# A change to a kernel

A Trainium2 kernel in raw Bass. Each change is traced through the code before it is run; then its result is given, and at the end why.

## The inputs

The reference program's inputs, by name, type and shape:

~~~text
x: float32 [6250, 256]
src: int32 [100000]
dst: int32 [100000]
edge_attr_256: float32 [100000, 256]
edge_attr_64: float32 [100000, 64]
edge_weight: float32 [100000]
L0_gnn_W: float32 [256, 256]
L0_gnn_att_src: float32 [4, 64]
L0_gnn_att_dst: float32 [4, 64]
L0_gnn_bias: float32 [256]
L0_gnn_prelu_a: float32 [1]
L1_gnn_W1: float32 [256, 256]
L1_gnn_b1: float32 [256]
L1_gnn_W2: float32 [256, 256]
L1_gnn_b2: float32 [256]
L1_gnn_gamma: float32 [256]
L1_gnn_beta: float32 [256]
L2_gnn_W: float32 [256, 256]
L2_gnn_b: float32 [256]
L3_gnn_Wq: float32 [256, 256]
L3_gnn_bq: float32 [256]
L3_gnn_Wk: float32 [256, 256]
L3_gnn_bk: float32 [256]
L3_gnn_Wv: float32 [256, 256]
L3_gnn_bv: float32 [256]
L3_gnn_We: float32 [64, 32]
L3_gnn_be: float32 [32]
L3_gnn_Wo: float32 [256, 256]
L3_gnn_bo: float32 [256]
L3_gnn_ln1_g: float32 [256]
L3_gnn_ln1_b: float32 [256]
L3_gnn_ln2_g: float32 [256]
L3_gnn_ln2_b: float32 [256]
L3_gnn_W1: float32 [256, 1024]
L3_gnn_b1: float32 [1024]
L3_gnn_W2: float32 [1024, 256]
L3_gnn_b2: float32 [256]
L3_gnn_alpha: float32 [1]
L3_gnn_beta: float32 [1]
~~~

## The kernel

This version passes the check below. Parts that the changes do not touch are left out, as marked.

~~~python
import numpy as np
from contextlib import ExitStack, contextmanager
import concourse.bass as bass
from concourse import mybir
F32 = mybir.dt.float32
I32 = mybir.dt.int32
BF16 = mybir.dt.bfloat16
ALU = mybir.AluOpType
ACT = mybir.ActivationFunctionType
AX = mybir.AxisListType
P = 128
N = 6250
E = 100000
D = 256
# ... lines 15 to 19 left out
GROUP = 4
RING = 4
STEPS = -(-(EDGE_TILES + NODE_TILES - 1) // (GROUP * RING)) * GROUP * RING
# ... lines 23 to 31 left out
BIG = 1.0e30
# ... lines 33 to 36 left out
    def sem(name):
        held.append(nc.alloc_semaphore(name=name))
        return held[-1]
# ... lines 40 to 44 left out
    def __init__(self, eng, sem, base=0):
        self.eng, self.sem, self.base, self.n = eng, sem, base, 0
    def tick(self, ins):
        ins.then_inc(self.sem, 1)
        self.n += 1
        return ins
# ... lines 51 to 69 left out
def one_ahead(eng, nc, table, top, ahead, now, depth=1):
    def one_pass(it, last):
        steps = None
        if table is not None:
            steps = load_indices(nc, eng, table, it * (RING * GROUP), RING * GROUP, top)
# ... lines 75 to 95 left out
    def sb(name, shape, dt=F32):
        return ctx.enter_context(nc.sbuf_tensor(name, shape, dt))
    def dram(name, shape, dt=F32):
        return nc.dram_tensor(name, shape, dt, kind="Internal").ap()
    k.lane = sb("lane", [P, 1])
    k.iota = sb("iota", [P, P])
    k.ident = sb("ident", [P, P])
# ... lines 103 to 112 left out
    k.psum = ctx.enter_context(nc.psum_tensor("psum", [P, 8, 512], F32))
# ... lines 114 to 152 left out
def transpose_pair(pe, psum_bank, rows, ident, halves=2):
# ... lines 154 to 158 left out
def prepare(nc, k, src, dst, weight, gcn_bias, x, w, att_src, att_dst, bias):
    with ExitStack() as ctx:
        def sb(name, shape, dt=F32):
            return ctx.enter_context(nc.sbuf_tensor(name, shape, dt))
        sem = ctx.enter_context(semaphores(nc))
# ... lines 164 to 195 left out
        link = sb("p_link", [1, 4, STEPS])
# ... lines 197 to 251 left out
        def _(pool):
# ... lines 253 to 265 left out
            pool.dma_start(k.rows_link.rearrange("(o a) s -> o a s", o=1), link[:]).then_inc(tables_stored, 16)
# ... lines 267 to 275 left out
        def _(act):
            act.dma_start(bias_row[:], gcn_bias.partition_broadcast(P)).then_inc(bias_landed, 16)
            act.wait_ge(bias_landed, 16)
            for half in k.gcn[1].rearrange("(h t p) d -> h p t d", h=2, p=P):
                act.dma_start(half, bias_row[:].unsqueeze(1).to_broadcast([P, NT // 2, D])).then_inc(table_out, 16)
            act.wait_ge(zeroed, 1)
            for table in k.gcn[2:]:
                for half in table.rearrange("(h t p) d -> h p t d", h=2, p=P):
                    act.dma_start(half, zero[:].unsqueeze(1).to_broadcast([P, NT // 2, D])).then_inc(table_out, 16)
# ... lines 285 to 424 left out
        def _(pe):
# ... lines 426 to 469 left out
            for it in passes(pe, NODE_PASSES):
                for b in range(PAIRS):
# ... lines 472 to 474 left out
                    transpose_pair(pe, k.psum[:, TURN_BANK + b % BANKS], xin[b], k.ident[:]).then_inc(turned, 1)
# ... lines 476 to 484 left out
def gat_edges(nc, k):
    H = 4
    SB = P // H
# ... lines 488 to 490 left out
    W = D + 2 * H + 1
    T = SB + 1
    NADD = SB + 2
    SETUP = 5
    with ExitStack() as ctx:
        def sb(name, shape, dt=F32):
            return ctx.enter_context(nc.sbuf_tensor(name, shape, dt))
        sem = ctx.enter_context(semaphores(nc))
        idx = [sb(f"e0_idx{u}", [P, SB], I32) for u in range(2)]
        rows = [sb(f"e0_rows{u}", [P, SB, W]) for u in range(2)]
# ... lines 501 to 506 left out
        far = [sb(f"e0_far{u}", [1, 2, H, T]) for u in range(2)]
        logit = sb("e0_logit", [P, H, SB])
        local = sb("e0_local", [P, P])
        links = sb("e0_links", [1, 2, H, SB])
        step_down = sb("e0_step_down", [1, H])
# ... lines 512 to 515 left out
        scale = sb("e0_scale", [P, H])
# ... lines 517 to 531 left out
        def _(sp):
            sp.wait_ge(cleared, SETUP)
            for it in ends_apart(sp, ROUNDS):
                for u in range(2):
# ... lines 536 to 540 left out
                    for a in range(2):
                        at = n * SB if a == 0 else (STEPS - SB) - n * SB
                        for to, row, lo in ((join, a, 1), (gap, 2 + a, 0)):
                            sp.dma_start(to[u][0:1, a, :, lo:lo + SB],
                                         k.rows_link[row:row + 1, bass.ds(at, SB)].unsqueeze(1)
                                         .to_broadcast([1, H, SB])).then_inc(tables_landed[u], 16)
# ... lines 547 to 566 left out
        def _(act):
            for u in range(2):
                act.copy(idx[u][:], k.src_idx[:, u * SB:(u + 1) * SB]).then_inc(idx_ready, 1)
            def weigh(n, u, q):
                for s in range(q * GROUP, (q + 1) * GROUP):
                    for h in range(H // 2, H):
                        at = slice(h * (D // H), (h + 1) * (D // H))
                        ins = act.activation(rows[u][:, s, at], rows[u][:, s, at], ACT.Copy,
                                             scale=rows[u][:, s, D + h:D + h + 1])
                ins.then_inc(half_weighed, 1)
            for it in ends_apart(act, ROUNDS):
                for u in range(2):
                    n = it * 2 + u
                    start = isinstance(it, int) and it == 0 and u == 0
                    for q in range(GB):
                        if not start:
                            if q == 0:
                                act.wait_ge(weight_ready, 2 * n)
# ... lines 585 to 588 left out
                        if q == 5:
                            act.wait_ge(step_ready, n + 1)
                            act.activation(shrink[:], step_down[:], ACT.Exp).then_inc(shrink_ready, 1)
                    act.wait_ge(arg_ready, n + 1)
                    act.activation(k.psum[:, WEIGHT, 0:P], logit[:].rearrange("p h s -> p (h s)"), ACT.Exp
                                   ).then_inc(weight_ready, 1)
                    act.activation(by_step(rows[u][:, :, D:D + H]), logit[:], ACT.Exp).then_inc(weight_ready, 1)
            act.wait_ge(weight_ready, 2 * BLOCKS)
# ... lines 597 to 599 left out
        def _(pe):
# ... lines 601 to 613 left out
            def add_up(n, u, q):
# ... lines 615 to 617 left out
                for s in range(GROUP):
                    pe.wait_ge(added, n * NADD + q * GROUP + s + (3 if q else 1))
# ... lines 620 to 625 left out
            for it in ends_apart(pe, ROUNDS):
                for u in range(2):
# ... lines 628 to 630 left out
                    for q in range(GB):
# ... lines 632 to 637 left out
                        if q == 4:
                            pe.wait_ge(local_ready, n + 1)
                            pe.matmul(k.psum[0:1, TURN, P:2 * P], local[:, P - 1:P], k.ident[:], start=True, stop=True)
                            pe.matmul(k.psum[0:1, TURN, 2 * P:3 * P], local[:, 0:1], k.anti[:], start=True, stop=True
                                      ).then_inc(ends_ready, 1)
                            pe.transpose(k.psum[:, BACK, 0:P], local[:], k.ident[:])
# ... lines 644 to 658 left out
        def _(dve):
            OPS = 13
            dve.sem_inc(spread_ready, RING)
            dve.sem_inc(added, GROUP)
# ... lines 663 to 665 left out
            for u in range(2):
                setup.tick(dve.memset(join[u][:], -BIG))
                setup.tick(dve.memset(far[u][:], -BIG))
            setup.wait()
            assert setup.n == SETUP
            dve.wait_ge(half_cleared, 1)
            def spread_group(n, u, q):
# ... lines 673 to 675 left out
                if q == 0:
                    dve.tensor_scalar(first[u][:], drow[0][:, 0:1], k.lane[:, 0:1], None, ALU.is_equal)
                dve.tensor_scalar(spread[q % 2][:], drow[q % RING][:], k.lane[:, 0:1], None, ALU.is_equal
# ... lines 679 to 684 left out
            def weigh(n, u, q):
                if q == 0:
                    dve.wait_ge(weight_ready, 2 * n + 2)
                at = slice(q * GROUP, (q + 1) * GROUP)
                w = k.psum[:, WEIGHT, 0:P].rearrange("p (h s) -> p s h", h=H)[:, at, 0:H // 2]
                half = rows[u][:, at, 0:D // 2].rearrange("p s (h c) -> p s h c", h=H // 2)
                dve.tensor_tensor(half, half, w.unsqueeze(3).to_broadcast([P, GROUP, H // 2, D // H]), ALU.mult
                                  ).then_inc(weighed, 1)
            def rescale(n, j):
                at = k.acc[:, bass.ds(j, 1), :].rearrange("p o w -> p (o w)")
                dve.wait_ge(added, n * NADD + GROUP)
                dve.tensor_tensor(at[:, 0:D].rearrange("p (h c) -> p h c", h=H),
                                  at[:, 0:D].rearrange("p (h c) -> p h c", h=H),
                                  scale[:].unsqueeze(2).to_broadcast([P, H, D // H]), ALU.mult).then_inc(added, 1)
                dve.tensor_tensor(at[:, D:D + H], at[:, D:D + H], scale[:], ALU.mult).then_inc(added, 1)
            def add_group(n, q, js):
                for s in range(GROUP):
                    st = q * GROUP + s
                    dve.wait_ge(summed, n * SB + st + 1 + 2 * SB)
                    dve.wait_ge(added, n * NADD + 2 + st + GROUP)
                    at = k.acc[:, bass.ds(js[st % 16], 1), :].rearrange("p o w -> p (o w)")
                    dve.tensor_tensor(at, at, k.psum[:, s, 0:W], ALU.add).then_inc(added, 1)
# ... lines 707 to 716 left out
            def local_max(n, it, u, ch):
                dve.wait_ge(turned, n + 1)
                dve.wait_ge(tables_landed[u], (it + 1) * (16 * (H + 4)))
                ch.then(dve.tensor_tensor_scan(local[:], stop[u][:, 0:P], k.psum[:, TURN, 0:P], -BIG,
                                               ALU.add, ALU.max))
                dve.tensor_tensor_scan(local[:, ::-1], stop[u][:, P:0:-1], local[:, ::-1], -BIG, ALU.add, ALU.max
                                       ).then_inc(local_ready, 1)
            def link_steps(n, u, ch):
                dve.wait_ge(ends_ready, n + 1)
                ends = k.psum[0:1, TURN, P:3 * P].rearrange("o (a h s) -> o a h s", a=2, h=H)
                ch.tick(dve.tensor_copy(far[u][:, 0, :, 0], far[1 - u][:, 0, :, SB]))
                ch.then(dve.tensor_copy(far[u][:, :, :, 1:T], ends))
                ch.then(dve.tensor_tensor_scan(far[u][:].rearrange("o a h s -> o (a h s)"),
                                               join[u][:].rearrange("o a h s -> o (a h s)"),
                                               far[u][:].rearrange("o a h s -> o (a h s)"), -BIG, ALU.add, ALU.max))
                dve.tensor_tensor(links[:], far[u][:, :, :, 0:SB], gap[u][:], ALU.add).then_inc(links_ready, 1)
                ch.then(dve.tensor_tensor(step_down[:], far[u][:, 0, :, 0], far[u][:, 1, ::-1, SB], ALU.subtract))
                dve.tensor_scalar(step_down[:], step_down[:], 0.0, None, ALU.min).then_inc(step_ready, 1)
            def find_top(n, u, ch):
                dve.wait_ge(back_ready, n + 1)
                steps = bass.ds(n * SB, SB)
                wide = lambda t: t[:, steps].unsqueeze(1).to_broadcast([P, H, SB])
                per_head = lambda t: t.rearrange("p (h s) -> p h s", h=H)
                ch.tick(dve.tensor_tensor(reach[:, 0], per_head(k.psum[:, BACK, P:2 * P]), wide(k.first_gap), ALU.add))
                ch.tick(dve.tensor_scalar(scale[:], k.psum[:, BACK, 3 * P:3 * P + H], -1.0, first[u][:, 0:1],
# ... lines 742 to 747 left out
                dve.tensor_copy(rows[u][:, :, D + 2 * H:W], k.is_last[:, steps].unsqueeze(2))
            for q in range(GB):
                spread_group(0, 0, q)
            for it in ends_apart(dve, ROUNDS):
                for u in range(2):
# ... lines 753 to 756 left out
                    for q in range(GB):
                        if not start:
                            weigh(n - 1, 1 - u, q)
# ... lines 760 to 777 left out
                        if q == 7:
                            dve.tensor_tensor(logit[:], logit[:], top[:], ALU.subtract).then_inc(arg_ready, 1)
                            ch.then(dve.tensor_scalar(scale[:], scale[:], 1.0, None, ALU.add))
# ... lines 781 to 787 left out
            for q in range(GB):
                weigh(last, 1, q)
# ... lines 790 to 798 left out
def one_hot(dve, k, out, g):
    return dve.tensor_tensor(out[:], k.iota[:].unsqueeze(1).to_broadcast([P, GROUP, P]),
                             k.dloc[:, bass.ds(g * GROUP, GROUP)].unsqueeze(2).to_broadcast([P, GROUP, P]),
# ... lines 802 to 804 left out
def over_tiles(row, width=D):
    return row.unsqueeze(1).to_broadcast([P, 2, width])
# ... lines 807 to 823 left out
    ch.then(dve.scalar_tensor_tensor(out=shift[:], in0=mean_var[:, :, 0], scalar=-1.0, in1=std[:],
                                     op0=ALU.mult, op1=ALU.mult))
def norm_rows(act, out, value, std, shift):
    for t in range(2):
        ins = act.activation(out[:, t, :], value[:, t, :], ACT.Identity, bias=shift[:, t:t + 1], scale=std[:, t:t + 1])
    return ins
def gat_finish(nc, k, x, slope):
    H = 4
    with ExitStack() as ctx:
        def sb(name, shape, dt=F32):
            return ctx.enter_context(nc.sbuf_tensor(name, shape, dt))
        sem = ctx.enter_context(semaphores(nc))
# ... lines 836 to 859 left out
        def per_head(table, m):
            return table[:, bass.ds(2 * m, 2), :].unsqueeze(3).to_broadcast([P, 2, H, D // H])
# ... lines 862 to 877 left out
        def _(act):
            act.wait_ge(diff_ready, 1)
            act.activation(scaled[:], scaled[:], ACT.Exp)
            act.activation(own[:], own[:], ACT.Exp).then_inc(exps_ready, 1)
            act.wait_ge(coef_ready, 1)
            def weigh_own(it, b):
                m = it * PAIRS + b
                act.wait_ge(loads[b], (it + 1) * 32)
                for t in range(2):
                    for h in range(H):
                        at = slice(h * (D // H), (h + 1) * (D // H))
                        ins = act.activation(hin[b][:, t, at], hin[b][:, t, at], ACT.Copy,
                                             scale=own[:, bass.ds(2 * m + t, 1), h])
# ... lines 891 to 894 left out
            def norm(it, b):
                m = it * PAIRS + b
                act.wait_ge(scale_ready, m + 1)
                for t in range(2):
                    ins = act.activation(k.acc[:, bass.ds(2 * m + t, 1), 0:D].rearrange("p o d -> p (o d)"),
                                         y[b][:, t, :], ACT.Identity, bias=shift[b][:, t:t + 1],
                                         scale=std[b][:, t:t + 1])
# ... lines 902 to 904 left out
        def _(dve):
# ... lines 906 to 910 left out
            flag = k.acc[:, :, D + 2 * H:D + 2 * H + 1].to_broadcast([P, NT, H])
# ... lines 912 to 914 left out
            ch.then(dve.tensor_scalar(den[:], flag, -1.0, BIG, ALU.add, ALU.mult))
# ... lines 916 to 928 left out
            def weigh_sums(it, b):
# ... lines 930 to 932 left out
                for t in range(2):
                    a = scaled[:, bass.ds(2 * m + t, 1), :].rearrange("p o h -> p (o h)")
                    ch.tick(dve.tensor_tensor(
                        y[b][:, t].rearrange("p (h c) -> p h c", h=H),
                        k.acc[:, bass.ds(2 * m + t, 1), 0:D].rearrange("p o (h c) -> p (o h) c", h=H),
                        a.unsqueeze(2).to_broadcast([P, H, D // H]), ALU.mult))
# ... lines 939 to 952 left out
            def scale(it, b):
# ... lines 954 to 959 left out
            staged([(1, weigh_sums), (2, scale), (1, combine)])(dve)
def gin_edges(nc, k, src_cols, edge_attr):
# ... lines 962 to 968 left out
    with ExitStack() as ctx:
        def sb(name, shape, dt=F32):
            return ctx.enter_context(nc.sbuf_tensor(name, shape, dt))
        sem = ctx.enter_context(semaphores(nc))
        tile_src = sb("g_tile_src", [P, TILE_COLS], I32)
        idx = sb("g_idx", [P, BATCHES * BATCH * GROUP], I32)
        rows = sb("g_rows", [P, RING_TILES, D])
# ... lines 976 to 982 left out
        src_landed, slots_ready, slot_chain, idx_ready, passed, moved, added, msg_ready = (
            sem(f"g_{n}") for n in ("src_landed", "slots_ready", "slot_chain", "idx_ready", "passed", "moved", "added",
# ... lines 985 to 996 left out
        class Group:
            def __init__(self, r, h, q):
                if q >= ROUND:
                    r, h, q = r + 1, h * -1 + 1, q - ROUND
                self.r, self.q, self.g = r, q, r * ROUND + q
                self.slot = h * (ROUND * GROUP) + q * GROUP
                self.has_tiles = not isinstance(r, int) or self.g < TILE_GROUPS
                self.live = not isinstance(r, int) or self.g < GROUPS
# ... lines 1005 to 1035 left out
        def _(act):
# ... lines 1037 to 1039 left out
            def move_group(at):
                act.wait_ge(attr_landed[at.q % BATCH], (at.r * 2 + at.q // BATCH + 1) * 16)
                act.wait_ge(added, at.g + 1)
                act.copy(flat(k.psum[:, 4 + 2 * (at.q % 2):6 + 2 * (at.q % 2), :]), flat(attr[at.q % BATCH][:])
                         ).then_inc(moved, 1)
            def relu_group(at):
                act.wait_ge(added, at.g + 1 + 2)
# ... lines 1047 to 1056 left out
            for r, h in walk(act):
                for q in range(ROUND):
                    if not Group(r, h, q).live:
# ... lines 1060 to 1068 left out
        def _(dve):
            dve.sem_inc(added, 2)
# ... lines 1071 to 1081 left out
            ch.then(dve.tensor_scalar(by_group(base_at), by_group(k.step_j)[:, :, 0:1].to_broadcast([1, GROUPS, GROUP]),
# ... lines 1083 to 1089 left out
            def add_group(at):
                dve.wait_ge(gathered[at.q], (at.r + 1) * (16 * GROUP))
                dve.wait_ge(moved, at.g + 1)
                dve.tensor_tensor(tiles_of(at), flat(k.psum[:, 4 + 2 * (at.q % 2):6 + 2 * (at.q % 2), :]),
                                  tiles_of(at), ALU.add).then_inc(added, 1)
            def sum_group(at, j):
                dve.wait_ge(summed, at.g + 1 + 2)
                dve.wait_ge(stepped, at.g + 2)
                to = k.acc[:, bass.ds(j, GROUP), :]
                dve.tensor_tensor(to, to, parts[:, at.q % 2 * GROUP:at.q % 2 * GROUP + GROUP, :], ALU.add
# ... lines 1100 to 1102 left out
            for r, h in walk(dve):
                for q in range(ROUND):
                    if not Group(r, h, q).live:
                        continue
                    if Group(r, h, q + 1).live:
# ... lines 1108 to 1114 left out
        def _(pe):
            pe.sem_inc(summed, 2)
            pe.wait_ge(slots_ready, 2)
            for r, h in walk(pe):
                for q in range(ROUND):
                    at = Group(r, h, q)
                    if not at.live:
                        continue
                    if q % 2 == 0:
                        m = load_indices(nc, pe, slot_at, at.g * GROUP, 2 * GROUP, RING_TILES - 1)
                        to = load_indices(nc, pe, part_at, at.g * GROUP, 2 * GROUP, 2 * GROUP - 1)
# ... lines 1126 to 1132 left out
                    for s in range(GROUP):
                        st = q % 2 * GROUP + s
                        pe.matmul(parts[:, bass.ds(to[st], 1), :].rearrange("p o d -> p (o d)"), onehot[q % 2][:, s, :],
# ... lines 1136 to 1139 left out
def turn_pair(pe, bank, rows, ident):
    for h in range(2):
        for t in range(2):
            at = (h * 2 + t) * P
            ins = pe.transpose(bank[:, at:at + P], rows[:, t, h * P:(h + 1) * P], ident)
    return ins
def gin_nodes(nc, k, w1, b1, w2, b2, gamma, beta, w_next):
    with ExitStack() as ctx:
        def sb(name, shape, dt=F32):
            return ctx.enter_context(nc.sbuf_tensor(name, shape, dt))
        sem = ctx.enter_context(semaphores(nc))
# ... lines 1151 to 1240 left out
        def _(pe):
# ... lines 1242 to 1248 left out
            def turn_z(it, b):
                m = it * PAIRS + b
                pe.wait_ge(z_copied, m + 1)
                turn_pair(pe, k.psum[:, Z_BANK], k.acc[:, 2 * m:2 * m + 2, 0:D], k.ident[:]).then_inc(z_turned, 1)
# ... lines 1253 to 1267 left out
            def turn_out(it, b):
# ... lines 1269 to 1271 left out
                turn_pair(pe, k.psum[:, OUT_BANK], out[b], k.ident[:]).then_inc(out_turned, 1)
# ... lines 1273 to 1316 left out
def gcn_edges(nc, k, edge_feat, we):
    with ExitStack() as ctx:
        def sb(name, shape, dt=F32):
            return ctx.enter_context(nc.sbuf_tensor(name, shape, dt))
        sem = ctx.enter_context(semaphores(nc))
        away = sb("c_away", [P, STEPS])
        earlier = sb("c_earlier", [P, P])
# ... lines 1324 to 1327 left out
        before = [sb(f"c_before{b}", [P, GROUP]) for b in range(2)]
# ... lines 1329 to 1331 left out
        update = [sb(f"c_update{q}", [P, GROUP, D]) for q in range(RING)]
# ... lines 1333 to 1375 left out
        def _(dve):
# ... lines 1377 to 1380 left out
            ch.then(dve.tensor_scalar(earlier[:], k.iota[:], k.lane[:, 0:1], None, ALU.is_lt))
            ch.then(dve.tensor_scalar(away[:], away[:], k.lane[:, 0:1], None, ALU.add))
# ... lines 1383 to 1485 left out
def gcn_nodes(nc, k, gamma, beta, wq, wk, wv, bqkv):
    with ExitStack() as ctx:
        def sb(name, shape, dt=F32):
            return ctx.enter_context(nc.sbuf_tensor(name, shape, dt))
        sem = ctx.enter_context(semaphores(nc))
# ... lines 1491 to 1575 left out
        def _(pe):
# ... lines 1577 to 1589 left out
            def turn_xn(it, b):
# ... lines 1591 to 1593 left out
                turn_pair(pe, k.psum[:, b % BANKS], xn[b], k.ident[:]).then_inc(turned, 1)
# ... lines 1595 to 1665 left out
def att_edges(nc, k):
    H = 8
    DH = D // H
    SB = P // H
# ... lines 1670 to 1672 left out
    BUFS = 3
    HOLD = BUFS * GB
    SLOT = 2 * D + H
    W = D + H
    T = SB + 1
# ... lines 1678 to 1686 stand in the diff
        sem = ctx.enter_context(semaphores(nc))
        idx = [sb(f"s3_idx{u}", [P, SB], I32) for u in range(BUFS)]
        rows = [sb(f"s3_rows{u}", [P, SB, SLOT]) for u in range(BUFS)]
        drow = [sb(f"s3_drow{q}", [P, GROUP * P], BF16) for q in range(GB)]
        edge_rows = [sb(f"s3_edge_rows{q}", [P, GROUP * DH]) for q in range(GB)]
# ... lines 1692 to 1696 left out
        logit = [sb(f"s3_logit{u}", [P, H, SB]) for u in range(BUFS)]
        first = [sb(f"s3_first{u}", [P, 1]) for u in range(BUFS)]
        stop = sb("s3_stop", [P, P + 1])
        local = sb("s3_local", [P, P + 2])
# ... lines 1701 to 1706 stand in the diff
        step_down, scale = sb("s3_step_down", [P, H]), sb("s3_scale", [P, H])
        gathered = [sem(f"s3_gathered{q}") for q in range(HOLD)]
        drow_landed = [sem(f"s3_drow_landed{q}") for q in range(GB)]
        rows_landed = [sem(f"s3_rows_landed{q}") for q in range(GB)]
        (tables_landed, cleared, idx_ready, passed, spread_ready, rows_moved, ep_added, looked_up, dotted,
         reduced, logit_ready, turned, scanned, local_ready, ends_ready, far_chain, far_ready, back_ready, topped,
         arg_ready, weight_ready, pool_weighed, act_weighed, off_ready, apart_ready, onehot_ready, summed, added) = (
             sem(f"s3_{n}") for n in (
                 "tables_landed", "cleared", "idx_ready", "passed", "spread_ready", "rows_moved", "ep_added",
# ... lines 1716 to 1726 stand in the diff
            with long_loop(eng, 0, (BLOCKS - 4) // BUFS) as it:
                for c in range(BUFS):
                    yield Block(it, c)
            for n in range(BLOCKS - 2, BLOCKS + 2):
# ... lines 1731 to 1734 left out
        class Group:
            def __init__(self, n, q, by=0):
                q += by
                self.q = q % GB
                shift = q // GB
                if isinstance(n, int):
                    n += shift
                    self.n, self.u, self.turn = n, n % BUFS, n // BUFS
                    self.live = 0 <= n < BLOCKS
                else:
                    c = n.c + 2 + shift
                    self.n, self.u, self.turn = n.it * BUFS + c, c % BUFS, n.it + c // BUFS
                    self.live = True
                self.g = self.n * GB + self.q
                self.slot = self.u * GB + self.q
                self.b = (self.u * GB + self.q) % 2
                self.steps = slice(self.q * GROUP, (self.q + 1) * GROUP)
# ... lines 1752 to 1754 left out
        def _(sp):
            sp.wait_ge(cleared, SETUP)
# ... lines 1757 to 1764 left out
            def load_tables(at):
                wait_if_any(sp, back_ready, at.n)
                sp.dma_start(stop[:], k.rows_stop[bass.ds(at.n * SB, SB), :].unsqueeze(0)
                             .to_broadcast([H, SB, P + 1])).then_inc(tables_landed, 16)
                for a in range(2):
                    begin = at.n * SB if a == 0 else (STEPS - SB) - at.n * SB
                    for to, row, lo in ((join, a, 1), (gap, 2 + a, 0)):
                        sp.dma_start(to[a:a + 1, :, lo:lo + SB],
                                     k.rows_link[row:row + 1, bass.ds(begin, SB)].unsqueeze(1)
                                     .to_broadcast([1, H, SB])).then_inc(tables_landed, 16)
# ... lines 1775 to 1777 left out
            for n in periods(sp):
                for q in range(GB):
                    ahead = Group(n, q, GB)
                    if ahead.live:
                        load_dst(ahead)
                        load_rows(ahead)
                    if q == 2 and Group(n, q).live:
                        load_tables(Group(n, 0))
        @block.gpsimd
        def _(pool):
# ... lines 1788 to 1797 left out
            def weigh(at):
                pool.wait_ge(weight_ready, 2 * at.n + 2)
                mine = rows[at.u][:, at.steps, D:D + ON_POOL * DH].rearrange("p s (h c) -> p s h c", h=ON_POOL)
                w = rows[at.u][:, at.steps, 2 * D:2 * D + ON_POOL]
                pool.tensor_tensor(mine, mine, w.unsqueeze(3).to_broadcast([P, GROUP, ON_POOL, DH]), ALU.mult
                                   ).then_inc(pool_weighed, 1)
            for q in range(GB):
                gather(Group(0, q))
            for n in periods(pool):
                for q in range(GB):
                    if Group(n, q, LEAD).live:
                        gather(Group(n, q, LEAD))
                    if Group(n, q, -WEIGH).live:
                        weigh(Group(n, q, -WEIGH))
        @block.scalar
        def _(act):
            act.wait_ge(cleared, SETUP)
            for u in range(2):
                act.copy(idx[u][:], k.src_idx[:, u * SB:(u + 1) * SB]).then_inc(idx_ready, 1)
            def spread_group(at):
# ... lines 1818 to 1822 left out
                if at.q == 0:
                    act.activation(first[at.u][:], off[:, 0:1], ACT.Relu, bias=one[:, 0:1], scale=-1.0)
                act.activation(spread[at.b][:], off[:], ACT.Relu, bias=one[:, 0:1], scale=-1.0
                               ).then_inc(spread_ready, 1)
            def move_rows(at):
                act.wait_ge(rows_landed[at.q], (at.n + 1) * 16)
                wait_if_any(act, ep_added, at.g)
                act.copy(k.psum[:, EP, 0:GROUP * DH], edge_rows[at.q][:]).then_inc(rows_moved, 1)
            def part(at):
                wait_if_any(act, onehot_ready, at.g)
                for s in range(GROUP):
                    ins = act.activation(apart[:, s, :], k.iota[:], ACT.Abs,
                                         bias=k.dloc[:, bass.ds(at.g * GROUP + s, 1)], scale=-1.0)
                ins.then_inc(apart_ready, 1)
            def mark(at):
                wait_if_any(act, summed, (at.g - 1) * GROUP)
                act.wait_ge(apart_ready, at.g + 1)
                act.activation(flat(onehot[at.b][:]), flat(apart[:]), ACT.Relu, bias=one[:, 0:1], scale=-1.0
                               ).then_inc(onehot_ready, 1)
# ... lines 1842 to 1848 stand in the diff
            def expo(at):
                act.wait_ge(arg_ready, at.n + 1)
                act.activation(by_step(rows[at.u][:, :, 2 * D:SLOT]), logit[at.u][:], ACT.Exp
                               ).then_inc(weight_ready, 1)
                act.activation(scale[:], step_down[:], ACT.Exp).then_inc(weight_ready, 1)
            def next_index(at):
                wait_if_any(act, reduced, (at.n - 2) * GB)
                act.copy(idx[at.u][:], k.src_idx[:, bass.ds(at.n * SB, SB)]).then_inc(idx_ready, 1)
            for q in range(2):
                spread_group(Group(0, q))
            move_rows(Group(0, 0))
            for n in periods(act):
                for q in range(GB):
                    if Group(n, q, 2).live:
                        spread_group(Group(n, q, 2))
                    at = Group(n, q, -WEIGH)
                    if at.live:
                        part(at)
                    if q == 2 and block_before(n, 1).live:
                        expo(block_before(n, 1))
                    if at.live:
                        weigh(at)
                    if Group(n, q, 1).live:
                        move_rows(Group(n, q, 1))
                    if at.live:
                        mark(at)
                    if q == 2 and block_before(n, -2).live:
                        next_index(block_before(n, -2))
        @block.tensor
        def _(pe):
            pe.wait_ge(cleared, SETUP)
# ... lines 1880 to 1883 left out
                for s in range(GROUP):
                    ins = pe.matmul(k.psum[:, LOOK + s // 2, (s % 2) * D:(s % 2 + 1) * D],
                                    spread[at.b][:, s * P:(s + 1) * P],
                                    k.q[:, bass.ds(j[s], 1), :].rearrange("p o d -> p (o d)"), start=True, stop=True)
                ins.then_inc(looked_up, 1)
# ... lines 1889 to 1894 stand in the diff
                        wait_if_any(pe, added, (at.n - 1) * NADD + 2 + (GB - 1) * GROUP + s + 1)
                    else:
                        pe.wait_ge(added, at.n * NADD + 2 + (at.q - 1) * GROUP + s + 1)
                    pe.matmul(k.psum[:, s, 0:W], onehot[at.b][:, s, :], rows[at.u][:, at.q * GROUP + s, D:SLOT],
                              start=True, stop=True).then_inc(summed, 1)
            def turn(at):
                pe.wait_ge(logit_ready, at.n + 1)
                pe.transpose(link[:, 0:P], logit[at.u][:].rearrange("p h s -> p (h s)"), k.ident[:]).then_inc(turned, 1)
# ... lines 1903 to 1910 stand in the diff
                wide = lambda t: t[:, steps].unsqueeze(1).to_broadcast([P, H, SB])
                per_head = lambda t: t.rearrange("p (h s) -> p h s", h=H)
                fwd, back = per_head(link[:, 2 * P:3 * P]), per_head(link[:, 3 * P:4 * P])
                pe.matmul(fwd, select[:, 0, :], far_gap[:, :, 0:SB], start=True, stop=False)
                pe.matmul(fwd, ident16[:], wide(k.first_gap), start=False, stop=True)
                pe.matmul(back, select[:, 1, :], far_gap[:, ::-1, SB - 1::-1], start=True, stop=False)
                pe.matmul(back, ident16[:], wide(k.last_gap), start=False, stop=True)
                pe.matmul(link[:, 0:H], select[:, 2, :], far_gap[:, :, 0], start=True, stop=False)
                pe.matmul(link[:, 0:H], select[:, 3, :], far_gap[:, ::-1, SB], start=False, stop=True
                          ).then_inc(back_ready, 1)
            look_up(Group(0, 0))
            for n in periods(pe):
                for q in range(GB):
                    done = block_before(n, 1)
                    if q == 0 and done.live:
                        ends(done)
                    if Group(n, q, 1).live:
                        look_up(Group(n, q, 1))
                    if Group(n, q, -SUM).live:
                        add_up(Group(n, q, -SUM))
                    if q == 0 and done.live:
                        hand_back(done)
                    if q == GB - 1 and Group(n, q).live:
                        turn(Group(n, q))
        @block.vector
        def _(dve):
            ch = Chain(dve, cleared)
            ch.tick(dve.memset(k.acc[:, 0:1, 0:D], 0.0))
            ch.tick(dve.memset(k.shared[:, :, D:W], 0.0))
            ch.tick(dve.memset(one[:], 1.0))
# ... lines 1941 to 1946 stand in the diff
            for a in range(4):
                ch.tick(dve.tensor_scalar(is_row[:, a:a + 1], k.lane[0:4, :], float(a), None, ALU.is_equal))
            ch.wait()
            ch.tick(dve.tensor_scalar(select[:, 2, :], k.iota[0:4, :], 0.0, is_row[:, 0:1], ALU.mult, ALU.add))
# ... lines 1951 to 1954 left out
            assert ch.n == SETUP
            def keys(at):
                return rows[at.u][:, at.steps, 0:D]
            def add_features(at):
                dve.wait_ge(gathered[at.slot], (at.turn + 1) * (16 * GROUP))
                dve.wait_ge(rows_moved, at.g + 1)
                to = keys(at).rearrange("p s (h c) -> p s h c", h=H)
                ep = k.psum[:, EP, 0:GROUP * DH].rearrange("p (s c) -> p s c", s=GROUP)
                dve.tensor_tensor(to, to, ep.unsqueeze(2).to_broadcast([P, GROUP, H, DH]), ALU.add).then_inc(ep_added, 1)
# ... lines 1964 to 1968 left out
            def reduce_heads(at):
                dve.wait_ge(dotted, at.g + 1)
                dve.tensor_reduce(logit[at.u][:, :, at.steps].rearrange("p h s -> p s h"),
                                  keys(at).rearrange("p s (h c) -> p s h c", h=H), AX.X, ALU.add).then_inc(reduced, 1)
            def finish_logits(at):
                dve.wait_ge(reduced, at.g + 1)
                w = k.weight[:, bass.ds(at.n * SB, SB)].unsqueeze(1).to_broadcast([P, H, SB])
                dve.scalar_tensor_tensor(out=logit[at.u][:], in0=logit[at.u][:], scalar=float(DH) ** -0.5, in1=w,
                                         op0=ALU.mult, op1=ALU.mult).then_inc(logit_ready, 1)
            def scan_on(at):
                dve.wait_ge(turned, at.n + 1)
                dve.wait_ge(tables_landed, (at.n + 1) * (16 * TABLES))
                dve.tensor_tensor_scan(local[:, 1:P + 1], stop[:, 0:P], link[:, 0:P], -BIG, ALU.add, ALU.max
                                       ).then_inc(scanned, 1)
            def scan_back(at):
                dve.wait_ge(scanned, at.n + 1)
# ... lines 1985 to 2000 stand in the diff
                dve.tensor_reduce(top[:].rearrange("p h s -> p (h s)"),
                                  link[:, P:4 * P].rearrange("p (a f) -> p f a", a=3), AX.X, ALU.max
                                  ).then_inc(topped, 1)
                dve.tensor_scalar(step_down[:], link[:, 0:H], 0.0, first[at.u][:, 0:1], ALU.min, ALU.mult)
# ... lines 2005 to 2020 stand in the diff
                st = at.q * GROUP + s
                dve.wait_ge(summed, at.g * GROUP + s + 1)
                dve.wait_ge(added, at.n * NADD + 2 + st)
                to = sums_of(j[s])
                dve.scalar_tensor_tensor(out=to, in0=to, scalar=k.keep[:, bass.ds(at.g * GROUP + s, 1)],
                                         in1=k.psum[:, s, 0:W], op0=ALU.mult, op1=ALU.add).then_inc(added, 1)
            for n in periods(dve):
                for q in range(GB):
                    at, done, sums = Group(n, q), block_before(n, 1), Group(n, q, -ADD)
                    j = None
                    if sums.live:
                        j = load_indices(nc, dve, k.step_j, sums.g * GROUP, GROUP, NODE_TILES - 1)
                    if at.live:
                        add_features(at)
                    if q == 0 and done.live:
                        scan_on(done)
                    if sums.live and sums.q == 0:
                        rescale(sums, j[0])
                    add_step(sums, 0, j)
                    if q == 0 and done.live:
# ... lines 2041 to 2048 stand in the diff
                    if q == 1 and done.live:
# ... lines 2050 to 2055 stand in the diff
                    if q == GB - 1 and at.live:
                        finish_logits(at)
# ... lines 2058 to 2063 stand in the diff
    NF = FF // P
    with ExitStack() as ctx:
        def sb(name, shape, dt=F32):
            return ctx.enter_context(nc.sbuf_tensor(name, shape, dt))
        sem = ctx.enter_context(semaphores(nc))
# ... lines 2069 to 2113 left out
        def _(pool):
            pool.wait_ge(share_ready, 1)
            def average(it, b):
                m = it * PAIRS + b
                pool.wait_ge(avg_turned, m + 1)
                for t in range(2):
                    w = share[:, bass.ds(2 * m + t, 1), :].rearrange("p o h -> p (o h)")
                    ins = pool.tensor_tensor(
                        avg[b % 3][:, t].rearrange("p (h c) -> p h c", h=H),
                        k.acc[:, bass.ds(2 * m + t, 1), 0:D].rearrange("p o (h c) -> p (o h) c", h=H),
                        w.unsqueeze(2).to_broadcast([P, H, D // H]), ALU.mult)
# ... lines 2125 to 2160 left out
        def _(pe):
# ... lines 2162 to 2186 left out
            def turn_avg(it, b):
# ... lines 2188 to 2190 left out
                turn_pair(pe, k.psum[:, AVG_BANK], avg[b % 3], k.ident[:]).then_inc(avg_turned, 1)
# ... lines 2192 to 2201 left out
            def turn_xn(it, b):
# ... lines 2203 to 2205 left out
                turn_pair(pe, k.psum[:, XN_BANK], y[b], k.ident[:]).then_inc(xn_turned, 1)
# ... lines 2207 to 2262 left out
def build(nc, a, out):
    with ExitStack() as ctx:
# ... lines 2265 to 2267 left out
        with scope("acc", [P, NT, D + 9]) as k.acc:
            with scope("is_last", [P, STEPS]) as k.is_last, scope("anti", [P, P]) as k.anti:
# ... lines 2270 to 2290 left out
def layout(i):
# ... lines 2292 to 2295 left out
    def column(name):
        return np.ascontiguousarray(i[name].reshape(-1, P).T)
    return {
        "x": padded(i["x"], NP, 0), "src": index("src", 0), "dst": index("dst", DST_PAD),
        "src_cols": np.ascontiguousarray(index("src", 0)[:TILE_COLS].T),
        "weight": index("edge_weight", 0), "edge_attr": padded(i["edge_attr_256"], EA_TILES * P, 0),
        "edge_feat": np.ascontiguousarray(padded(i["edge_attr_64"], EA_TILES * P, 0).T),
# ... lines 2303 to 2326 left out
~~~

## The check

Each version is built for the chip and then run in the instruction-level simulator with its race detector on. The run must end, and the outputs must be finite and agree with the reference within bounds. A version can fail by a data race, a semaphore race, a deadlock, NaN or inf, wrong values, a read of memory that it has not written, or a refusal by the build. The simulator fills memory that was never written with NaN and refuses most reads of bytes that still belong to an earlier tile.

## Change 1, to the kernel above

~~~diff
--- before.py
+++ after.py
@@ -1678,9 +1678,9 @@
     NADD = SB + 2
     LEAD = 4
     WEIGH, SUM, ADD = 6, 7, 8
-    ON_POOL = 5
+    ON_POOL, ON_ACT = 4, 5
     LOOK, EP, LINK = 4, 6, 7
-    SETUP = 18
+    SETUP = 19
     with ExitStack() as ctx:
         def sb(name, shape, dt=F32):
             return ctx.enter_context(nc.sbuf_tensor(name, shape, dt))
@@ -1701,6 +1701,7 @@
         join, far_gap = sb("s3_join", [2, H, T]), sb("s3_far_gap", [4, H, T])
         far, gap = far_gap[0:2], far_gap[2:4]
         select = sb("s3_select", [4, 4, P])
+        limit = sb("s3_limit", [2, 1])
         is_row = sb("s3_is_row", [4, 4])
         anti, ident16 = sb("s3_anti", [P, P]), sb("s3_ident16", [P, P], BF16)
         top = sb("s3_top", [P, H, SB])
@@ -1716,11 +1717,15 @@
                  "looked_up", "dotted", "reduced", "logit_ready", "turned", "scanned", "local_ready", "ends_ready",
                  "far_chain", "far_ready", "back_ready", "topped", "arg_ready", "weight_ready", "pool_weighed",
                  "act_weighed", "off_ready", "apart_ready", "onehot_ready", "summed", "added"))
+        dve_weighed = sem("s3_dve_weighed")
         block = ctx.enter_context(nc.Block())
         dloc_rows = k.rows_dloc.rearrange("(o s) l -> o (s l)", o=1)
         by_step = lambda t: t.rearrange("p s h -> p h s")
         link = k.psum[:, LINK, :]
+        ends_in = link[0:2, 2 * P:2 * P + H * T].rearrange("a (h s) -> a h s", h=H)
+        scale_in = link[:, 2 * P:2 * P + H]
         TABLES = 5
+        scale_moved = sem("s3_scale_moved")
         def periods(eng):
             for n in (0, 1):
                 yield n
@@ -1842,7 +1847,7 @@
             def weigh(at):
                 act.wait_ge(weight_ready, 2 * at.n + 2)
                 for s in range(at.q * GROUP, (at.q + 1) * GROUP):
-                    for h in range(ON_POOL, H):
+                    for h in range(ON_ACT, H):
                         mine = rows[at.u][:, s, D + h * DH:D + (h + 1) * DH]
                         ins = act.activation(mine, mine, ACT.Copy, scale=rows[at.u][:, s, 2 * D + h:2 * D + h + 1])
                 ins.then_inc(act_weighed, 1)
@@ -1889,6 +1894,7 @@
             def add_up(at):
                 pe.wait_ge(pool_weighed, at.g + 1)
                 pe.wait_ge(act_weighed, at.g + 1)
+                pe.wait_ge(dve_weighed, at.g + 1)
                 pe.wait_ge(onehot_ready, at.g + 1)
                 for s in range(GROUP):
                     if at.q == 0:
@@ -1903,8 +1909,8 @@
             def ends(at):
                 pe.wait_ge(local_ready, at.n + 1)
                 pe.transpose(link[:, P:2 * P], local[:, 1:P + 1], k.ident[:])
-                pe.matmul(link[0:2, 3 * P:4 * P], local[:, P:P + 2], k.ident[:], start=True, stop=False)
-                pe.matmul(link[0:2, 3 * P:4 * P], local[:, 0:2], anti[:], start=False, stop=True).then_inc(ends_ready, 1)
+                pe.matmul(link[0:2, 0:P], local[:, P:P + 2], k.ident[:], start=True, stop=False)
+                pe.matmul(link[0:2, 0:P], local[:, 0:2], anti[:], start=False, stop=True).then_inc(ends_ready, 1)
             def hand_back(at):
                 pe.wait_ge(far_ready, at.n + 1)
                 steps = bass.ds(at.n * SB, SB)
@@ -1941,6 +1947,7 @@
             ch.tick(dve.tensor_scalar(minus_lane[:], k.lane[:], -1.0, None, ALU.mult))
             ch.tick(dve.memset(join[:], -BIG))
             ch.tick(dve.memset(far_gap[:], -BIG))
+            ch.tick(dve.tensor_scalar(limit[:], k.lane[0:2, :], -2.0 * BIG, BIG, ALU.mult, ALU.add))
             ch.tick(dve.memset(local[:], 0.0))
             ch.tick(dve.tensor_scalar(anti[:], k.iota[:], k.lane[:, 0:1], float(P - 1), ALU.add, ALU.is_equal))
             ch.tick(dve.tensor_copy(ident16[:], k.ident[:]))
@@ -1985,16 +1992,15 @@
                 dve.tensor_tensor_scan(local[:, P:0:-1], stop[:, P:0:-1], local[:, P:0:-1], -BIG, ALU.add, ALU.max
                                        ).then_inc(local_ready, 1)
             def carry_on(at):
-                dve.tensor_copy(far[0:1, :, 0], far[0:1, :, SB]).then_inc(far_chain, 1)
+                dve.wait_ge(ends_ready, at.n + 1)
+                dve.tensor_scalar(ends_in[:, :, 0], far[:, :, SB], limit[:, 0:1], None, ALU.min).then_inc(far_chain, 1)
             def take_ends(at):
-                dve.wait_ge(ends_ready, at.n + 1)
-                dve.wait_ge(far_chain, 2 * at.n + 1)
-                dve.tensor_copy(far[:, :, 1:T], link[0:2, 3 * P:4 * P].rearrange("a (h s) -> a h s", h=H)
+                dve.tensor_copy(ends_in[:, :, 1:T], link[0:2, 0:P].rearrange("a (h s) -> a h s", h=H)
                                 ).then_inc(far_chain, 1)
             def link_steps(at):
                 dve.wait_ge(far_chain, 2 * at.n + 2)
                 dve.tensor_tensor_scan(far[:].rearrange("a h s -> a (h s)"), join[:].rearrange("a h s -> a (h s)"),
-                                       far[:].rearrange("a h s -> a (h s)"), -BIG, ALU.add, ALU.max
+                                       ends_in.rearrange("a h s -> a (h s)"), -BIG, ALU.add, ALU.max
                                        ).then_inc(far_ready, 1)
             def find_top(at):
                 dve.wait_ge(back_ready, at.n + 1)
@@ -2005,16 +2011,24 @@
             def below_top(at):
                 dve.wait_ge(topped, at.n + 1)
                 dve.tensor_tensor(logit[at.u][:], logit[at.u][:], top[:], ALU.subtract).then_inc(arg_ready, 1)
+            def weigh(at):
+                dve.wait_ge(weight_ready, 2 * at.n + 2)
+                mine = rows[at.u][:, at.steps, D + ON_POOL * DH:D + ON_ACT * DH].rearrange("p s (h c) -> p s h c", c=DH)
+                w = rows[at.u][:, at.steps, 2 * D + ON_POOL:2 * D + ON_ACT]
+                dve.tensor_tensor(mine, mine, w.unsqueeze(3).to_broadcast([P, GROUP, ON_ACT - ON_POOL, DH]), ALU.mult
+                                  ).then_inc(dve_weighed, 1)
             def sums_of(j):
                 return k.acc[:, bass.ds(j, 1), :].rearrange("p o w -> p (o w)")
             def rescale(at, j):
                 to = sums_of(j)
                 dve.wait_ge(weight_ready, 2 * at.n + 2)
                 wait_if_any(dve, added, at.n * NADD)
+                dve.tensor_copy(scale_in, scale[:]).then_inc(scale_moved, 1)
+                dve.wait_ge(scale_moved, at.n + 1)
                 dve.tensor_tensor(to[:, 0:D].rearrange("p (h c) -> p h c", h=H),
                                   to[:, 0:D].rearrange("p (h c) -> p h c", h=H),
-                                  scale[:].unsqueeze(2).to_broadcast([P, H, DH]), ALU.mult).then_inc(added, 1)
-                dve.tensor_tensor(to[:, D:W], to[:, D:W], scale[:], ALU.mult).then_inc(added, 1)
+                                  scale_in.unsqueeze(2).to_broadcast([P, H, DH]), ALU.mult).then_inc(added, 1)
+                dve.tensor_tensor(to[:, D:W], to[:, D:W], scale_in, ALU.mult).then_inc(added, 1)
             def add_step(at, s, j):
                 if not at.live:
                     return
@@ -2041,8 +2055,6 @@
                         scan_back(done)
                     if at.live:
                         times_query(at)
-                    if q == 0 and done.live:
-                        carry_on(done)
                     add_step(sums, 1, j)
                     if at.live:
                         reduce_heads(at)
@@ -2050,6 +2062,7 @@
                         find_top(done)
                     add_step(sums, 2, j)
                     if q == 0 and done.live:
+                        carry_on(done)
                         take_ends(done)
                     if q == 1 and done.live:
                         below_top(done)
@@ -2058,6 +2071,8 @@
                     if q == 0 and done.live:
                         link_steps(done)
                     add_step(sums, 3, j)
+                    if Group(n, q, -WEIGH).live:
+                        weigh(Group(n, q, -WEIGH))
 def att_nodes(nc, k, wo, w1, w2, b1, rows, mixes, out_dram):
     H = 8
     FF = 1024
~~~

### Trace

1. Hunks in order.
- `ON_POOL` goes 5→4, `ON_ACT = 5` is new, `SETUP` goes 18→19.
- New SBUF `limit` [2,1].
- New semaphores `dve_weighed` and `scale_moved`; new PSUM views `ends_in` (`link[0:2, 256:392]`) and `scale_in` (`link[:, 256:264]`).
- ACT `weigh` covers heads 5..7.
- PE `add_up` also waits `dve_weighed`.
- `ends` writes `link[0:2, 0:128]` instead of columns 384:512.
- A setup tick writes `limit`.
- `carry_on` and `take_ends` write `ends_in`; `link_steps` scans from `ends_in` into `far`.
- New DVE `weigh` for head 4; `rescale` copies `scale` to `scale_in` and reads it there.
- `carry_on` moves beside `take_ends`; DVE `weigh` is called at the end of each q.

2. Head split. With DH = 32, Pool takes `rows[..., D:D + ON_POOL * DH]`, columns 256:384, heads 0..3. DVE takes 384:416, head 4. ACT takes 416:512, heads 5..7. Weights are at 512:516, 516:517 and 517:520. All eight heads are covered once with no shared bytes. The DVE view is [P,4,1,32], and `w.unsqueeze(3)` broadcasts to the same shape. Both inputs are SBUF and start at partition 0, so the quadrant warning in the Trainium skill's VectorE page does not apply.

3. Setup. One `ch.tick` is added and `SETUP` rises by one, so `assert ch.n == SETUP` agrees. `limit` = lane·(−2·BIG) + BIG gives BIG on row 0 and −BIG on row 1, exactly in fp32, because doubling is exact. Its first reader is `carry_on`, behind `dve.wait_ge(ends_ready, at.n + 1)`. PE begins with `pe.wait_ge(cleared, SETUP)`, so `limit` and the `far_gap` memset have landed by then.

4. DVE `weigh` trips, with GB = 16/4 = 4. `Group(n, q, -6)`: n=0 gives blocks −2 and −1, not live. n=1: q=2 gives (0,0), q=3 gives (0,1). n=2: q=0 gives (0,2), q=1 gives (0,3), q=2 gives (1,0). At n=BLOCKS+1, q=0,1 give the last block's groups 2 and 3, and q=2,3 are not live. Every group is met once, in order, so `dve_weighed >= at.g + 1` has the right meaning. In the symbolic loop, `c = n.c + 2 + shift` with shift −2 or −1 stays nonnegative.

5. Can the new wait deadlock? DVE at (n, q=2) waits `weight_ready` 2(n−1)+2. ACT gives it in `expo` at its q=2, after `arg_ready` from `below_top` at DVE q=1, which is earlier. Printed work ahead of `expo` is `part`, needing `onehot_ready`, and ACT's own earlier groups. `move_rows(n,2)` at ACT q=1 needs `ep_added` from DVE q=1. `mark` at q=1 needs sums through (n−2,1), issued by PE in q=0. Lines 1818–1822 of `spread_group` are left out.
PE `add_up(n−2,0)` runs at period n−1, q=3, and needs DVE's weigh from q=2 of that period. `add_up(n−2,1)` at period n, q=0 needs the weigh at period n−1, q=3. `add_up(n−2,2)` at q=1 needs the weigh ending DVE q=0. The consumer `add_step` for (n−2,0) starts in period n. Each producer comes before its consumer and no printed cycle forms.

6. PE q=0 with the moved `carry_on`. PE issues `ends`, `look_up`, `add_up(n−2,1)`, `hand_back`. DVE issues, among others and in this order, `scan_on`, `rescale`, `add_step 0`, `scan_back`, `add_step 1`, `add_step 2`, `carry_on`, `take_ends`, `link_steps`, `add_step 3`. `add_up(n−2,1)` at s=3 waits for `add_step` 3 of (n−2,0). DVE reaches that without `back_ready`, since `link_steps` waits only `far_chain`. `back_ready` is first awaited in `find_top` at q=1. This closes.

7. Does `ends` overwrite logits still being read? `turn` put them in `link[:,0:128]`, and `scan_on` reads them. `scan_back` waits `scanned`, then signals `local_ready`, for which `ends` waits. The old `step_down` read of `link[:,0:H]` belongs to the previous period; `arg_ready` and `logit_ready` follow it on the in-order DVE queue, and PE's `turn` waits `logit_ready` before it overwrites those columns. In `ends`, the first matmul has `start=True` and the second accumulates. No other group is open in that bank, so the Trainium skill's PSUM warning about one group clearing another's bits is not triggered.

8. Bank LINK collisions, which the Trainium skill's PSUM page counts per bank × quadrant.
- PE `turn` runs between `logit_ready` and `turned`. DVE's next LINK access is `scan_on`, behind `turned`.
- `rescale` follows `scan_on`, and PE's next LINK write is `ends`, behind `local_ready`. Are the `scale_in` reads complete by then? `add_step 0` waits `added` at n·NADD + 2 before `scan_back`, so both multiplies have finished.
- Between `local_ready` and `ends_ready` DVE performs `times_query`, `add_step 1`, `reduce_heads`, `add_step 2`. The printed ones use banks 0..3 or SBUF; most of `times_query` is left out. The LINK write in `carry_on` is behind `ends_ready`.
- Between `far_ready` and `back_ready`: `add_step`, `weigh`, `add_features` (bank 6), none on LINK.
- Tail n = BLOCKS+1: `rescale` runs without `scan_on`. PE's last LINK write is `hand_back(BLOCKS−1)`, already awaited through `back_ready` at n=BLOCKS, q=1.
All closed.

9. Data in the shared columns. `scale_in` (256:264) is consumed inside `rescale`; `carry_on` later overwrites rows 0..1 of it. `ends` touches only 0:256. `ends_in` column 0 comes from `carry_on` and columns 1:17 from `take_ends`, so all 136 words are written before the scan, which waits `far_chain >= 2n+2`. Each call adds one, so both must finish. The removed `2n+1` wait guarded an overwrite of `far[..., SB]`; `take_ends` no longer writes `far`. `hand_back` rewrites 256:512 after `far_ready`, so `find_top` reads only its values.

10. Is the carried value the same? Row 0: min(far[0,h,16], BIG) keeps the previous scanned tail. Row 1: min(far, BIG·−1) gives −BIG for a normal tail, as the memset and scan kept it. `far` was written by the previous `link_steps`, whose `far_ready` precedes the `back_ready` that DVE awaited. It is next written after `ends_ready`, later on PE than the previous `hand_back` reads of `far_gap`.

11. Operands. Each new DVE instruction has at most one PSUM tensor input: `scale_in` beside `to` in SBUF, `ends_in` beside `join`. PSUM outputs are fp32. `scale_moved` is awaited between the copy and its reads, as the VectorE page requires for same-engine read-after-write. ACT rewrites `scale` only after `arg_ready` at q=1, later than the copy at q=0.

12. Row reuse. Pool's gather waits (1788–1797) are left out. Any gate protecting PE's reads by `summed` also covers DVE `weigh`, since `add_up` waits `dve_weighed`. SBUF growth is one [2,1] tile.

13. Weighing: no fault follows from the printed lines. The riskiest new access is `scale_in` in the bank that PE writes. It closes because `add_step 0`'s `dve.wait_ge(added, at.n * NADD + 2 + st)` stands before `local_ready`. The remaining risk lies in omitted gates. The forecast is a pass.

Verdict before the run: it passes the check (chance of passing: 86 in 100).

### Result

The version passed the check.

## Why change 1 passed

A near version failed with a data race:

~~~text
PsumBankConflict: PSUM bank conflict (core 0): DVE WRITE(psum) and the earlier Activation WRITE(psum) both use PSUM bank 6, partitions 0-31, and nothing orders them: the earlier instruction is Activation instruction #3555 and engine DVE is only synchronized with Activation instructions through #3552.
Prior Instruction I-23524 : ACT TensorCopy wait:S[s3_ep_added]>=5 out=[dt.float32@psum_set+3072:[[4096, 128], [1, 128]]] in=[dt.float32@s3_edge_rows1_set:[[128, 128], [1, 128]]]  update:S[s3_rows_moved]++1
Current Instruction I-26837 : DVE TensorCopy out=[dt.float32@psum_set+3328:[[4096, 1], [17, 8]]] in=[dt.float32@s3_far_gap_set+16:[[136, 1], [17, 8]]]  update:S[s3_far_chain]++1
~~~

From that version to this one (the hunks that bear on the fault; 2 others are left out):

~~~diff
--- before.py
+++ after.py
@@ -1722,7 +1723,8 @@
         by_step = lambda t: t.rearrange("p s h -> p h s")
         link = k.psum[:, LINK, :]
-        scale = k.psum[:, EP, P:P + H]
-        ends_in = k.psum[0:2, EP, 2 * P:2 * P + H * T].rearrange("a (h s) -> a h s", h=H)
+        ends_in = link[0:2, 2 * P:2 * P + H * T].rearrange("a (h s) -> a h s", h=H)
+        scale_in = link[:, 2 * P:2 * P + H]
         TABLES = 5
+        scale_moved = sem("s3_scale_moved")
         def periods(eng):
             for n in (0, 1):
@@ -1908,6 +1910,6 @@
                 pe.wait_ge(local_ready, at.n + 1)
                 pe.transpose(link[:, P:2 * P], local[:, 1:P + 1], k.ident[:])
-                pe.matmul(link[0:2, 3 * P:4 * P], local[:, P:P + 2], k.ident[:], start=True, stop=False)
-                pe.matmul(link[0:2, 3 * P:4 * P], local[:, 0:2], anti[:], start=False, stop=True).then_inc(ends_ready, 1)
+                pe.matmul(link[0:2, 0:P], local[:, P:P + 2], k.ident[:], start=True, stop=False)
+                pe.matmul(link[0:2, 0:P], local[:, 0:2], anti[:], start=False, stop=True).then_inc(ends_ready, 1)
             def hand_back(at):
                 pe.wait_ge(far_ready, at.n + 1)
@@ -1946,5 +1948,5 @@
             ch.tick(dve.memset(join[:], -BIG))
             ch.tick(dve.memset(far_gap[:], -BIG))
-            ch.tick(dve.memset(ends_in, -BIG))
+            ch.tick(dve.tensor_scalar(limit[:], k.lane[0:2, :], -2.0 * BIG, BIG, ALU.mult, ALU.add))
             ch.tick(dve.memset(local[:], 0.0))
             ch.tick(dve.tensor_scalar(anti[:], k.iota[:], k.lane[:, 0:1], float(P - 1), ALU.add, ALU.is_equal))
@@ -1991,9 +1993,8 @@
                                        ).then_inc(local_ready, 1)
             def carry_on(at):
-                dve.tensor_copy(ends_in[0:1, :, 0], far[0:1, :, SB]).then_inc(far_chain, 1)
+                dve.wait_ge(ends_ready, at.n + 1)
+                dve.tensor_scalar(ends_in[:, :, 0], far[:, :, SB], limit[:, 0:1], None, ALU.min).then_inc(far_chain, 1)
             def take_ends(at):
-                dve.wait_ge(ends_ready, at.n + 1)
-                dve.wait_ge(far_chain, 2 * at.n + 1)
-                dve.tensor_copy(ends_in[:, :, 1:T], link[0:2, 3 * P:4 * P].rearrange("a (h s) -> a h s", h=H)
+                dve.tensor_copy(ends_in[:, :, 1:T], link[0:2, 0:P].rearrange("a (h s) -> a h s", h=H)
                                 ).then_inc(far_chain, 1)
             def link_steps(at):
@@ -2023,8 +2024,10 @@
                 dve.wait_ge(weight_ready, 2 * at.n + 2)
                 wait_if_any(dve, added, at.n * NADD)
+                dve.tensor_copy(scale_in, scale[:]).then_inc(scale_moved, 1)
+                dve.wait_ge(scale_moved, at.n + 1)
                 dve.tensor_tensor(to[:, 0:D].rearrange("p (h c) -> p h c", h=H),
                                   to[:, 0:D].rearrange("p (h c) -> p h c", h=H),
-                                  scale.unsqueeze(2).to_broadcast([P, H, DH]), ALU.mult).then_inc(added, 1)
-                dve.tensor_tensor(to[:, D:W], to[:, D:W], scale, ALU.mult).then_inc(added, 1)
+                                  scale_in.unsqueeze(2).to_broadcast([P, H, DH]), ALU.mult).then_inc(added, 1)
+                dve.tensor_tensor(to[:, D:W], to[:, D:W], scale_in, ALU.mult).then_inc(added, 1)
             def add_step(at, s, j):
                 if not at.live:
@@ -2053,6 +2056,4 @@
                     if at.live:
                         times_query(at)
-                    if q == 0 and done.live:
-                        carry_on(done)
                     add_step(sums, 1, j)
                     if at.live:
@@ -2062,4 +2063,5 @@
                     add_step(sums, 2, j)
                     if q == 0 and done.live:
+                        carry_on(done)
                         take_ends(done)
                     if q == 1 and done.live:
~~~

The easiest place to break is the choice of PSUM bank for `ends_in` and `scale_in`. A DVE access to a bank is safe only while no other engine may use the same bank × quadrant.

The near version kept `ends_in` in `EP`, bank 6 (3072 = 6 × 512). ACT refills that bank one group ahead: `add_features` of group 4 raises `ep_added` to 5 and frees ACT's group-5 `move_rows`, I-23524. DVE's `carry_on`, I-26837, wrote at +3328 without a later `rows_moved` wait. The message gives the rule: same bank, shared partitions, nothing orders them. The columns differed (0:128 against columns inside 256:392), which does not help.

This version puts both views in `link`, which among the printed lines only PE and DVE touch. `carry_on` moves down and starts with `dve.wait_ge(ends_ready, at.n + 1)`. PE's next LINK write, `hand_back`, waits `far_ready`, raised by `link_steps` after both writes. `scale_in` is finished before `local_ready` because `add_step` waits `added` at `at.n * NADD + 2 + st`.

For `ends_in`, the move needed two more edits. `ends` now targets 0:128, since 384:512 would overlap `ends_in` in 384:392. `hand_back` overwrites `ends_in` every block, so `carry_on` rewrites both rows through `limit`; a setup memset would no longer last.

The trace in hindsight. The forecast was right, and step 8 decided it by walking bank LINK as bank × quadrant, with steps 6, 7 and 9 closing the order around `ends`, `carry_on` and `hand_back`. No step that carries the forecast is false, but step 9 is too wide in two places. `carry_on` rewrites only column 256 of `scale_in`, in rows 0..1, and `take_ends` rewrites the other seven. `find_top` also reads 128:256, which the transpose in `ends` writes, so it does not read only `hand_back`'s values. Step 13 ranks `scale_in` as riskiest, while the near run broke first on `ends_in`; step 8 had closed that access too. Several places rest on left-out lines, among them step 5 on `spread_group`, step 12 on Pool's gather waits, and step 8 on `times_query`, whose whole definition is left out, not most of it; it also runs between `far_ready` and `back_ready`, as does `reduce_heads`, though that list omits both. The pass settles these doubts for the check only; a chip run is not run.

To carry over. When a scratch view moves into a PSUM bank, list every engine that uses that bank, including work issued a group ahead, and find the wait on each side of each access; disjoint columns do not separate them.
